# A change to a kernel

A Trainium2 kernel in raw Bass. Each change is traced through the code before it is run; then its result is given, and at the end why.

## The inputs

From the reference program:

~~~python
kernel_name = 'mk_lm_tower_d1_tok_ids256_r4_c5d1f5'
~~~

The reference program's inputs, by name, type and shape:

~~~text
x: int32 [2, 2048]
L0_tok_a_n: float32 [50257, 64]
L0_tok_b_n: float32 [50257, 64]
L0_tok_rule_transform: float32 [100, 64, 64]
L0_tok_token_rules: int32 [50257]
L0_tok_proj_w: float32 [64, 64]
L0_tok_proj_b: float32 [64]
L0_attn_key_matrices: float32 [8, 64, 64]
L0_attn_query_matrices: float32 [8, 64, 64]
L0_attn_value_in_matrices: float32 [8, 64, 64]
L0_attn_value_out_matrices: float32 [8, 64, 64]
L0_ffn_Wq_pk: float32 [64, 512]
L0_ffn_pk_keys: float32 [2, 64, 8, 32]
L0_ffn_Wq: float32 [64, 512]
L0_ffn_keys_table: float32 [32768, 64]
L0_ffn_values_table: float32 [32768, 64]
L0_ffn_Wo: float32 [512, 64]
~~~

## The kernel

This version passes the check below. Parts that the changes do not touch are left out, as marked.

~~~python
import math
from contextlib import ExitStack
import numpy as np
import concourse.bass as bass
from concourse import mybir
F32 = mybir.dt.float32
BF16 = mybir.dt.bfloat16
I32 = mybir.dt.int32
U32 = mybir.dt.uint32
ALU = mybir.AluOpType
ACT = mybir.ActivationFunctionType
AX = mybir.AxisListType.X
P = 128
BANK = 512
BLK = BANK // P
EPS = 1e-5
LOWEST = -3.0e38
TOPK = 16
RSQRT_SEED = 0x5F3759DF
ROUND = 1.5 * 2.0**23
def two_pi_parts():
    c1 = np.float32(6.28125)
    c2 = np.float32(np.floor((2 * math.pi - float(c1)) * 2.0**26) / 2.0**26)
    c3 = np.float32(2 * math.pi - float(c1) - float(c2))
    return float(c1), float(c2), float(c3)
def staircase():
    runs, at = [], 0
    for a in range(TOPK):
        n = TOPK // (a + 1)
        if runs and runs[-1][2] == n:
            runs[-1][1] += 1
        else:
            runs.append([a, 1, n, at])
        at += n
    return runs, at
def lm_block(nc, x, a_n, b_n, rule_transform, token_rules, proj_w, proj_b, key_m, query_m, vin_m,
             vout_m, wq_pk, pk_keys, wq, keys_table, values_table, wo, out):
    NB, S = x.shape
    T = S // P
    VOCAB, D = a_n.shape
    H = key_m.shape[0]
    PAIRS = H // 2
    NRULES = rule_transform.shape[0]
    RC = NRULES // 2
    MG = 5
    RG = RC // MG
    NKEYS = pk_keys.shape[1]
    ROWS = keys_table.shape[0]
    HROWS = ROWS // H
    NP = 2 * H
    RUNS, NC = staircase()
    SLOTS = 4
    EQH = 2
    LEAD = 3
    RING = LEAD + 1
    GT = 4
    CODE = 2 * ROWS
    assert CODE * NC < 2**24
    RS = RG // 5
    assert H == 8 and RG == 5 * RS and H // EQH == 4
    assert D == 64 and NKEYS == D and NRULES % (2 * MG) == 0
    kv_table = nc.dram_tensor("kv_table", [ROWS, 2 * D], F32, kind="Internal").ap()
    plan = [("embed", 0), ("rows", 0)]
    def plan_front(t):
        if t < T:
            if (t + 1) % GT == 0 and t + 1 < T:
                plan.append(("embed", (t + 1) // GT))
            plan.append(("front", t))
    for t in range(LEAD):
        plan_front(t)
        plan.append(("choice", t))
    for t in range(T):
        if t:
            plan.append(("back", t - 1))
        plan_front(t + LEAD)
    plan.append(("back", T - 1))
    chosen_in_back = lambda t: t + LEAD if t + LEAD < T else None
    heads_at = {}
    for t in range(T):
        if t == 0:
            places = [("front", LEAD - 1, h) for h in (1, 3, 5, 7)] + [("front", LEAD, h) for h in (1, 3, 5, 7)]
        elif t + LEAD < T:
            places = [("back", t - 1, h) for h in (2, 3, 5, 7)] + [("front", t + LEAD, h) for h in (0, 3, 6, 7)]
        elif t < T - 1:
            places = [("back", t - 1, h) for h in range(H)]
        else:
            places = [("back", t - 1, h) for h in (1, 3, 5, 7)] + [("back", t, h) for h in (3, 3, 5, 5)]
        for h in range(H):
            heads_at.setdefault(places[h], []).append((t, h))
    order = [(1 if what == "front" else 2, t) for what, t in plan if what in ("front", "back")]
    n_chunks = lambda t: (t + BLK) // BLK
    first_chunk, first_head, CHUNKS = {}, {}, 0
    for n, at in enumerate(order):
        first_chunk[at], first_head[at] = CHUNKS, n * H
        CHUNKS += H * n_chunks(at[1])
    with ExitStack() as ctx:
        def sb(name, shape, dt=F32):
            return ctx.enter_context(nc.sbuf_tensor(name, shape, dt))
        def sem(name):
            return ctx.enter_context(nc.semaphore(name))
        k2T = sb("k2T", [P, PAIRS, S])
        v2 = sb("v2", [P, T, H, D + 1])
        x1T = sb("x1T", [P, S])
        x1 = sb("x1", [P, T, D + 1])
        e_a = sb("e_a", [P, 2, GT, D])
        e_b = sb("e_b", [P, 2, GT, D])
        quotient = sb("quotient", [P, T])
        rule_of = sb("rule_of", [P, T])
        ids = sb("ids", [P, T], I32)
        rule_i = sb("rule_i", [P, 2, GT], I32)
        rules = sb("rules", [P, RC, D])
        M1 = sb("M1", [P, H * D])
        WX1 = sb("WX1", [D + 1, H, D + 1])
        WX2 = sb("WX2", [D + 1, H, D + 1])
        A = sb("A", [P, NP * NKEYS])
        Wq = sb("Wq", [P, H * D])
        projT = sb("projT", [P, 2 * D])
        projb = sb("projb", [P, 1])
        ident = sb("ident", [P, P])
        ident_bf = sb("ident_bf", [P, P], BF16)
        mask = sb("mask", [P, P], BF16)
        half = sb("half", [P, 1])
        head_row = sb("head_row", [P, H, TOPK])
        place = sb("place", [P, NC])
        freq = sb("freq", [P, D])
        angular = sb("angular", [P, D])
        fT = sb("fT", [P, P])
        base2 = sb("base2", [P, P])
        rule_row = sb("rule_row", [P, P])
        masked = sb("masked", [P, 2, MG, P])
        h0 = sb("h0", [P, D])
        hT = sb("hT", [D, P])
# ... lines 133 to 153 left out
        G = sb("G", [P, SLOTS, TOPK, 2 * D])
# ... lines 155 to 163 left out
        bank = [ctx.enter_context(nc.psum_tensor(f"bank{i}", [P, BANK], F32)) for i in range(8)]
        SB, TB, VB, FB = bank[0:4], bank[4], bank[5:7], bank[7]
        trig = masked[:].rearrange("p a b c -> p (a b c)")[:, 0:4 * GT * D].rearrange("p (n t f) -> p n t f", n=4, f=D)
        scores_pk = work[:, 0:NP * NKEYS].rearrange("p (n k) -> p n k", k=NKEYS)
        raw = lambda n, width: k2T[0:D, n // 4, (n % 4) * 512:(n % 4) * 512 + width]
        rawK, rawQ, rawVin, rawVout, rawWpk, rawPk, rawProj = (raw(n, 512) for n in range(7))
        KT, QT, VinT = (k2T[0:D, 2, n * 512:(n + 1) * 512] for n in range(3))
# ... lines 171 to 200 left out
        with nc.Block() as setup:
            @setup.sync
            def _(sp):
                def load(dst, src):
                    sp.dma_start(dst, src).then_inc(s_wload, 16)
# ... lines 206 to 221 left out
            def _(pool):
                steps = [0]
                def step(ins):
                    steps[0] += 1
                    ins.then_inc(s_pool, 1)
                    pool.wait_ge(s_pool, steps[0])
# ... lines 228 to 239 left out
                step(nc.gpsimd.iota(freq[:], pattern=[[1, D]], base=1, channel_multiplier=0,
                               allow_small_or_imprecise_dtypes=True))
                step(nc.gpsimd.tensor_scalar(place[:], place[:], float(CODE), None, ALU.mult))
                nc.gpsimd.memset(half[D:P, :], -1.0).then_inc(s_const, 1)
            @setup.scalar
# ... lines 245 to 293 left out
            def _(dve):
                for zero in (M1[D:P, :], A[D:P, :], Wq[D:P, :], projT[D:P, :], fT[D:P, :], q1[:], q2[:], WX1[:], WX2[:]):
                    last = nc.vector.memset(zero, 0.0)
                last.then_inc(s_cleared, 1)
                dve.wait_ge(s_cleared, 1)
                nc.vector.memset(WX1[D:D + 1, :, D:D + 1], 1.0)
                nc.vector.memset(WX2[D:D + 1, :, D:D + 1], 1.0)
                nc.vector.memset(pkD, 0.0).then_inc(s_zero, 1)
                nc.vector.memset(x1[:, :, D:D + 1], 1.0)
                nc.vector.memset(v2[:, :, :, D:D + 1], 1.0)
        def batch(b):
            with nc.Block() as block:
                @block.sync
                def _(sp):
                    x_tiles = x.rearrange("b (t p) -> b p t", p=P)
                    out_tiles = out.rearrange("b (t p) e -> b t p e", p=P)
                    with nc.allow_non_contiguous_dma(reason="one id for each partition"):
                        sp.dma_start(ids[:], x_tiles[bass.ds(b, 1), :, :].rearrange("o p t -> p (o t)")).then_inc(s_ids, 16)
                    for t in range(T):
                        sp.wait_ge(s_h, order.index((2, t)) + 1)
                        sp.dma_start(out_tiles[bass.ds(b, 1), t, :, :].rearrange("o p e -> p (o e)"),
                                     obuf[:, t % 2, :]).then_inc(s_out[t % 2], 16)
                    for n in range(2):
                        sp.wait_ge(s_out[n], 16 * T // 2)
                @block.gpsimd
                def _(pool):
                    def embedding(g):
                        if g >= 2:
                            pool.wait_ge(s_fT, GT * (g - 1))
                        for j in range(GT):
                            t = g * GT + j
                            at = bass.IndirectOffsetOnAxis(ap=ids[:, t:t + 1].bitcast(U32), axis=0)
                            e = g % 2
                            pool.indirect_dma_start(e_a[:, e, j, :], None, a_n, at).then_inc(s_emb[e], 16)
                            pool.indirect_dma_start(e_b[:, e, j, :], None, b_n, at).then_inc(s_emb[e], 16)
                            pool.indirect_dma_start(rule_i[:, e, j:j + 1], None, token_rules.unsqueeze(1), at).then_inc(s_emb[e], 16)
                    pool.wait_ge(s_ids, 16)
                    embedding(0)
                    embedding(1)
                    pool.wait_ge(s_table, 32)
                    for t in range(T):
                        g = (t + LEAD + 1) // GT
                        if (t + LEAD + 1) % GT == 0 and 2 <= g < T // GT:
                            embedding(g)
                        pool.wait_ge(s_row, t + 1)
                        for h in range(H):
# ... lines 340 to 342 left out
                            for r in range(TOPK):
                                c = h * TOPK + r
                                pool.indirect_dma_start(
                                    G[:, n % SLOTS, r, :], None, kv_table,
                                    bass.IndirectOffsetOnAxis(ap=row_u[:, t % RING, c:c + 1], axis=0),
                                ).then_inc(s_g[n % SLOTS], 16)
# ... lines 349 to 354 left out
                def _(act):
                    def attention(att, t):
                        g0, n0, n = first_chunk[att, t], first_head[att, t], n_chunks(t)
                        widths = [min(BLK, t + 1 - BLK * c) * P for c in range(n)]
                        total = H * n
                        def copy_probsT(k):
                            g, width = g0 + k, widths[k % n]
                            act.wait_ge(s_tr, g + 1)
                            if g >= 2:
                                act.wait_ge(s_pv, g - 1)
                            nc.scalar.copy(probsT[:, g % 2, 0:width], TB[:, 0:width]).then_inc(s_pt, 1)
                        def copy_zT(h):
                            act.wait_ge(s_pv, g0 + (h + 1) * n)
                            if n0 + h >= 2:
                                act.wait_ge(s_y, n0 + h - 1)
                            nc.scalar.copy(zT[:, h % 2, :], VB[h % 2][0:D + 1, 0:P]).then_inc(s_zTs, 1)
                        def new_keys(k):
                            if att == 2 and k < total and k % (2 * n) == 0:
                                copy_pair(t, k // (2 * n), g0 + k)
                        for k in range(min(4, total)):
                            new_keys(k)
                        for k in range(total + 2):
                            if n > 1 and 1 <= k <= total:
                                copy_probsT(k - 1)
                            if k < total:
                                h, c, g = k // n, k % n, g0 + k
                                if c == 0:
                                    beside(att, t, h)
                                    act.wait_ge(s_max, n0 + h + 1)
                                if g >= 4:
                                    act.wait_ge(s_tr, g - 3)
                                nc.scalar.activation(probs[:, g % 4, 0:widths[c]], SB[g % 4][:, 0:widths[c]], ACT.Exp,
                                                     bias=nmax[:, h:h + 1]).then_inc(s_exp, 1)
                            if n == 1 and 1 <= k <= total:
                                copy_probsT(k - 1)
                            new_keys(k + 4)
                            if k >= 2 and (k - 1) % n == 0:
                                copy_zT((k - 1) // n - 1)
                    def copy_pair(t, c, g):
                        act.wait_ge(s_comb, t * H + 2 * c + 2)
                        hs = slice(2 * c, 2 * c + 2)
                        nc.scalar.copy(k_rows[:, c * P:(c + 1) * P].rearrange("p (h f) -> p h f", f=D),
                                       kv[:, hs, 0:D]).then_inc(s_ks, 1)
                        nc.scalar.copy(v2[:, t, hs, 0:D], kv[:, hs, D:2 * D]).then_inc(s_vs, 1)
                        act.wait_ge(s_kT, t * PAIRS + c + 1)
                        nc.scalar.copy(k2T[:, c, t * P:(t + 1) * P], SB[g % 4][:, 0:P]).then_inc(s_kTs, 1)
                    def embed(g):
                        act.wait_ge(s_angle, g + 1)
                        nc.scalar.activation(trig[:, 2:4, :, :], trig[:, 2:4, :, :], ACT.Sin).then_inc(s_trig, 1)
                    def row_step(t, step):
                        done = t + 1
                        if step == 0:
                            act.wait_ge(s_fT, done)
                            nc.scalar.copy(fT[0:D, :], FB[0:D, 0:P]).then_inc(s_fTs, 1)
                        elif step == 1:
                            act.wait_ge(s_base, done)
                            if t:
                                act.wait_ge(s_mask, t * RG)
                            nc.scalar.activation(base2[:], FB[:, P:2 * P], ACT.Identity, bias=projb[:, 0:1])
                            nc.scalar.activation(rule_row[:], FB[:, 2 * P:3 * P], ACT.Identity,
                                                 bias=half[:, 0:1]).then_inc(s_bases, 1)
                        elif step == 7:
                            act.wait_ge(s_ruled, done * RG)
                            nc.scalar.copy(hT[:], FB[0:D, 0:P]).then_inc(s_hTs, 1)
                    def rows_end(t):
                        act.wait_ge(s_xT, t + 1)
                        nc.scalar.copy(x1T[:, t * P:(t + 1) * P], FB[:, 2 * P:3 * P]).then_inc(s_xTs, 1)
                    def choice_step(t, step):
                        if step == 4:
                            act.wait_ge(s_fd, t + 1)
                            w = weight[:, t % RING, :, :]
                            nc.scalar.activation(w, w, ACT.Exp).then_inc(s_fe, 1)
                    def beside(att, t, h):
                        if att == 1 and t + 1 < T:
                            row_step(t + 1, h)
                        if att == 2 and chosen_in_back(t) is not None:
                            choice_step(chosen_in_back(t), h)
                    def front(t):
                        done = t + 1
                        act.wait_ge(s_q1, done)
                        for r in range(2):
                            rows = slice(r * D, (r + 1) * D)
                            last = nc.scalar.copy(q1[rows, r:H:2, :], FB[rows, :].rearrange("p (c q) -> p c q", q=P))
                        last.then_inc(s_q1s, 1)
                        attention(1, t)
                        if t + 1 < T:
                            rows_end(t + 1)
                        act.wait_ge(s_x2T, done)
                        nc.scalar.copy(x2T[:], FB[:, 0:P]).then_inc(s_x2Ts, 1)
                        act.wait_ge(s_sim, done)
                        if t:
                            act.wait_ge(s_row, t)
                        for n in range(2):
                            last = nc.scalar.copy(work[:, n * BANK:(n + 1) * BANK], SB[n][:, :])
                        last.then_inc(s_sims, 1)
                        act.wait_ge(s_q2, done)
                        nc.scalar.mul(qT2[:, t % RING, :, :], FB[:, :].rearrange("p (c q) -> p c q", q=P),
                                      float(D) ** -0.5).then_inc(s_q2s, 1)
                    def back(t):
                        act.wait_ge(s_q2s, t + 1)
                        for r in range(2):
                            rows = slice(r * D, (r + 1) * D)
                            last = nc.scalar.copy(q2[rows, r:H:2, :], qT2[rows, t % RING, :, :])
                        last.then_inc(s_q2p, 1)
                        attention(2, t)
                    for what, t in plan:
                        if what == "embed":
                            embed(t)
                        elif what == "rows":
                            for step in range(H):
                                row_step(t, step)
                            rows_end(t)
                        elif what == "choice":
                            for step in range(H):
                                choice_step(t, step)
                        elif what == "front":
                            front(t)
                        elif what == "back":
                            back(t)
                @block.tensor
                def _(pe):
                    def attention(att, t):
                        g0, n0, n = first_chunk[att, t], first_head[att, t], n_chunks(t)
                        blocks = [min(BLK, t + 1 - BLK * c) for c in range(n)]
                        total = H * n
                        def scores(k):
                            h, c, g = k // n, k % n, g0 + k
                            if g >= 4:
                                pe.wait_ge(s_exp, g - 3)
                            if att == 2 and k % (2 * n) == 0:
                                pair = h // 2
                                pe.wait_ge(s_ks, t * PAIRS + pair + 1)
                                nc.tensor.transpose(SB[g % 4][:, 0:P], k_rows[:, pair * P:(pair + 1) * P],
                                                    ident[:]).then_inc(s_kT, 1)
                                pe.wait_ge(s_vs, t * PAIRS + pair + 1)
                                pe.wait_ge(s_kTs, t * PAIRS + pair + 1)
                            keys = slice(c * BANK, c * BANK + blocks[c] * P)
                            q = (q1 if att == 1 else q2)[:, h, :]
                            k_all = x1T[:, keys] if att == 1 else k2T[:, h // 2, keys]
                            diagonal = c == n - 1
                            last = nc.tensor.matmul(SB[g % 4][:, 0:blocks[c] * P], q, k_all, start=True, stop=not diagonal)
                            if diagonal:
                                last = nc.tensor.matmul(SB[g % 4][:, (blocks[c] - 1) * P:blocks[c] * P], ident_bf[:],
                                                        mask[:], start=False, stop=True)
                            last.then_inc(s_qk, 1)
                        def transposes(k):
                            g = g0 + k
                            pe.wait_ge(s_exp, g + 1)
                            if g >= 1:
                                pe.wait_ge(s_pt, g)
                            for j in range(blocks[k % n]):
                                last = nc.tensor.transpose(TB[:, j * P:(j + 1) * P],
                                                           probs[:, g % 4, j * P:(j + 1) * P], ident[:])
                            last.then_inc(s_tr, 1)
                        def weigh_values(k):
                            h, c, g = k // n, k % n, g0 + k
                            pe.wait_ge(s_pt, g + 1)
                            if c == 0 and n0 + h >= 2:
                                pe.wait_ge(s_acc, n0 + h - 1)
                            for j in range(blocks[c]):
                                at = c * BLK + j
                                v = x1[:, at, :] if att == 1 else v2[:, at, h, :]
                                last = nc.tensor.matmul(VB[h % 2][0:D + 1, 0:P], v, probsT[:, g % 2, j * P:(j + 1) * P],
                                                        start=at == 0, stop=at == t)
                            last.then_inc(s_pv, 1)
                        def project(h):
                            pe.wait_ge(s_zTs, n0 + h + 1)
                            nc.tensor.matmul(VB[h % 2][:, 0:D + 1], zT[:, h % 2, :], (WX1 if att == 1 else WX2)[:, h, :],
                                             start=True, stop=True).then_inc(s_y, 1)
                        for k in range(min(4, total)):
                            scores(k)
                        for k in range(total + 2):
                            values_first = n > 1 and k % n == 0
                            if values_first and k:
                                weigh_values(k - 1)
                            if k < total:
                                if k % n == 0 and att == 1 and t + 1 < T:
                                    row_step(t + 1, k // n)
                                transposes(k)
                            if k + 4 < total:
                                scores(k + 4)
                            if 1 <= k <= total and not values_first:
                                weigh_values(k - 1)
                            if k >= 2 and (k - 1) % n == 0:
                                project((k - 1) // n - 1)
                        pe.wait_ge(s_h, order.index((att, t)) + 1)
                    def row_step(t, step):
                        done = t + 1
                        if step == 0:
                            if t % GT == 0:
                                pe.wait_ge(s_four, t // GT + 1)
                            nc.tensor.transpose(FB[0:D, 0:P], e_a[:, t // GT % 2, t % GT, :], ident[:]).then_inc(s_fT, 1)
                        elif step == 1:
                            pe.wait_ge(s_fTs, done)
                            nc.tensor.matmul(FB[:, P:2 * P], projT[:], fT[:], start=True, stop=True)
                            nc.tensor.matmul(FB[:, 2 * P:3 * P], rule_of[:, t:t + 1].to_broadcast([P, P]), ident[:],
                                             start=True, stop=True).then_inc(s_base, 1)
                        elif step < 7:
                            for g in range((step - 2) * RS, (step - 1) * RS):
                                pe.wait_ge(s_mask, t * RG + g + 1)
                                for j in range(MG):
                                    c = g * MG + j
                                    last = nc.tensor.matmul(FB[0:D, 0:P], rules[:, c, :], masked[:, g % 2, j, :],
                                                            start=c == 0, stop=c == RC - 1)
                                last.then_inc(s_ruled, 1)
                        elif step == 7:
                            pe.wait_ge(s_hTs, done)
                            nc.tensor.transpose(FB[:, P:P + D], hT[:], ident[0:D, 0:D]).then_inc(s_h0, 1)
                    def rows_end(t):
                        pe.wait_ge(s_xd, t + 1)
                        nc.tensor.transpose(FB[:, 2 * P:3 * P], xd[:].rearrange("p r f -> p (r f)"), ident[:]).then_inc(s_xT, 1)
                        pe.wait_ge(s_xTs, t + 1)
                    def front(t):
                        done = t + 1
                        for c in range(PAIRS):
                            last = nc.tensor.matmul(FB[:, c * P:(c + 1) * P], M1[:, c * P:(c + 1) * P],
                                                    x1T[:, t * P:(t + 1) * P], start=True, stop=True)
                        last.then_inc(s_q1, 1)
                        pe.wait_ge(s_q1s, done)
                        attention(1, t)
                        if t + 1 < T:
                            rows_end(t + 1)
                        pe.wait_ge(s_x2, done)
                        nc.tensor.transpose(FB[:, 0:P], xd[:].rearrange("p r f -> p (r f)"), ident[:]).then_inc(s_x2T, 1)
                        pe.wait_ge(s_x2Ts, done)
                        for n in range(2):
                            last = nc.tensor.matmul(SB[n][:, :], x2T[:], A[:, n * BANK:(n + 1) * BANK], start=True, stop=True)
                        last.then_inc(s_sim, 1)
                        for c in range(PAIRS):
                            last = nc.tensor.matmul(FB[:, c * P:(c + 1) * P], Wq[:, c * P:(c + 1) * P], x2T[:],
                                                    start=True, stop=True)
                        last.then_inc(s_q2, 1)
                        pe.wait_ge(s_sims, done)
                        pe.wait_ge(s_q2s, done)
                    def back(t):
                        pe.wait_ge(s_q2p, t + 1)
                        attention(2, t)
                    for what, t in plan:
                        if what == "rows":
                            for step in range(H):
                                row_step(t, step)
                            rows_end(t)
                        elif what == "front":
                            front(t)
                        elif what == "back":
                            back(t)
                @block.vector
                def _(dve):
                    steps = [0]
                    def link(ins):
                        steps[0] += 1
                        ins.then_inc(s_dve, 1)
                        dve.wait_ge(s_dve, steps[0])
                    V = nc.vector
                    def divide_ids():
                        f, qa, qb, r = (work[:, n * T:(n + 1) * T] for n in range(4))
                        r0 = quotient[:]
                        inv = float(np.float32(1.0) / np.float32(VOCAB))
                        hi, lo = float(VOCAB // 256 * 256), float(VOCAB % 256)
                        dve.wait_ge(s_ids, 16)
                        link(V.tensor_copy(f, ids[:]))
                        link(V.tensor_scalar(r0, f, inv, None, ALU.mult))
                        link(V.tensor_scalar(qa.bitcast(I32), r0.bitcast(I32), -4096, None, ALU.bitwise_and))
                        link(V.tensor_tensor(qb, r0, qa, ALU.subtract))
                        link(V.scalar_tensor_tensor(r, qa, -hi, f, ALU.mult, ALU.add))
                        link(V.scalar_tensor_tensor(r, qa, -lo, r, ALU.mult, ALU.add))
                        link(V.scalar_tensor_tensor(r, qb, -hi, r, ALU.mult, ALU.add))
                        link(V.scalar_tensor_tensor(r, qb, -lo, r, ALU.mult, ALU.add))
                        link(V.scalar_tensor_tensor(r0, r, inv, r0, ALU.mult, ALU.add))
                        link(V.tensor_scalar(angular[:], freq[:], float(np.float32(2.0 * math.pi)), None, ALU.mult))
                    def embed(g):
                        shape = [P, GT, D]
# ... lines 627 to 629 left out
                        link(V.tensor_scalar(k, ang, 1.0 / (2.0 * math.pi), ROUND, ALU.mult, ALU.add))
                        link(V.tensor_scalar(k, k, ROUND, None, ALU.subtract))
                        for c in two_pi_parts():
                            link(V.scalar_tensor_tensor(ang, k, -c, ang, ALU.mult, ALU.add))
# ... lines 634 to 643 left out
                    def layernorm_scale(src):
                        v, y, u = rs[:, 0:1], rs[:, 1:2], rs[:, 2:3]
                        link(V.bn_stats(stats[:], src))
                        link(V.bn_aggr(meanvar[:], stats[:]))
                        link(V.tensor_scalar(v, meanvar[:, 1:2], EPS, None, ALU.add))
                        link(V.tensor_scalar(u.bitcast(I32), v.bitcast(I32), 1, None, ALU.logical_shift_right))
                        link(V.tensor_scalar(y.bitcast(I32), u.bitcast(I32), -1.0, float(RSQRT_SEED), ALU.mult, ALU.add))
                        for _ in range(3):
                            link(V.tensor_scalar(u, y, y, v, ALU.mult, ALU.mult))
                            link(V.tensor_scalar(u, u, -0.5, 1.5, ALU.mult, ALU.add))
                            link(V.tensor_tensor(y, y, u, ALU.mult))
                    def combine_at(stage, tile, place):
                        for t, h in heads_at.get((stage, tile, place), ()):
                            n = t * H + h
                            slot = n % SLOTS
                            uses = len(range(slot, T * H, SLOTS))
                            if t:
                                dve.wait_ge(s_ks, (t - 1) * PAIRS + h // 2 + 1)
                                dve.wait_ge(s_vs, (t - 1) * PAIRS + h // 2 + 1)
                            dve.wait_ge(s_g[slot], 256 * (n // SLOTS + 1))
                            w = weight[:, t % RING, h, :]
                            acc = kv[:, h, :]
                            for r in range(TOPK):
                                if r == 0:
                                    last = V.tensor_scalar(acc, G[:, slot, 0, :], w[:, 0:1], None, ALU.mult)
                                else:
                                    link(last)
                                    last = V.scalar_tensor_tensor(acc, G[:, slot, r, :], w[:, r:r + 1], acc, ALU.mult, ALU.add)
                            last.then_inc(s_comb, 1)
                    def attention(att, t):
                        g0, n0, n = first_chunk[att, t], first_head[att, t], n_chunks(t)
                        widths = [min(BLK, t + 1 - BLK * c) * P for c in range(n)]
                        before, total = (h0[:], h1[:, t % RING, :]) if att == 1 else (h1[:, t % RING, :], obuf[:, t % 2, :])
                        def add(h):
                            dve.wait_ge(s_y, n0 + h + 1)
                            y = VB[h % 2]
                            link(V.reciprocal(rec[:, h % 2:h % 2 + 1], y[:, D:D + 1]))
                            last = V.scalar_tensor_tensor(total, y[:, 0:D], rec[:, h % 2:h % 2 + 1],
                                                          total if h else before, ALU.mult, ALU.add)
                            last.then_inc(s_acc, 1)
                            dve.wait_ge(s_acc, n0 + h + 1)
                        for h in range(H + 2):
                            if h < H:
                                for c in range(n):
                                    g = g0 + h * n + c
                                    dve.wait_ge(s_qk, g + 1)
                                    dst = nmax[:, h:h + 1] if n == 1 else mx[:, h % 2, c:c + 1]
                                    last = V.tensor_reduce(dst, SB[g % 4][:, 0:widths[c]], AX, ALU.max, negate=n == 1)
                                if n > 1:
                                    link(last)
                                    last = V.tensor_reduce(nmax[:, h:h + 1], mx[:, h % 2, 0:n], AX, ALU.max, negate=True)
                                last.then_inc(s_max, 1)
                            if att == 1 and t + 1 < T and h <= H:
                                row_step(t + 1, h)
                            if att == 2 and chosen_in_back(t) is not None and h < H:
                                choice_step(chosen_in_back(t), h)
                            combine_at("front" if att == 1 else "back", t, h)
                            if h >= 2:
                                add(h - 2)
                        nc.vector.sem_inc(s_h, 1)
                    def top8(values, largest, index, rank, n):
                        ranks = slice(rank, rank + 8)
                        for j in range(n):
                            last = V.max(largest[:, j, ranks], values[:, j, :])
                        link(last)
                        for j in range(n):
                            last = V.max_index(index[:, j, ranks], largest[:, j, ranks], values[:, j, :])
                        if rank + 8 < TOPK:
                            for j in range(n):
                                last = V.match_replace(values[:, j, :], largest[:, j, ranks], values[:, j, :], LOWEST)
                        link(last)
                    def row_step(t, step):
                        done = t + 1
                        if 1 <= step < 6:
                            dve.wait_ge(s_bases, done)
                            for g in range((step - 1) * RS, step * RS):
                                if t * RG + g >= 2:
                                    dve.wait_ge(s_ruled, t * RG + g - 1)
                                for j in range(MG):
                                    last = V.scalar_tensor_tensor(masked[:, g % 2, j, :], rule_row[:],
                                                                  2.0 * (g * MG + j), base2[:], ALU.is_equal, ALU.mult)
                                last.then_inc(s_mask, 1)
                        elif step == 8:
                            dve.wait_ge(s_h0, done)
                            link(V.tensor_copy(h0[:], FB[:, P:P + D]))
                            layernorm_scale(h0[:])
                            V.tensor_scalar(xd[:], h0[:].unsqueeze(1).to_broadcast([P, 2, D]), meanvar[:, 0:1],
                                            rs[:, 1:2], ALU.subtract, ALU.mult)
                            V.tensor_scalar(x1[:, t, 0:D], h0[:], meanvar[:, 0:1], rs[:, 1:2],
                                            ALU.subtract, ALU.mult).then_inc(s_xd, 1)
                    def front(t):
                        attention(1, t)
                        h = h1[:, t % RING, :]
                        layernorm_scale(h)
                        if t + 1 < T:
                            dve.wait_ge(s_xT, t + 2)
                        V.tensor_scalar(xd[:], h.unsqueeze(1).to_broadcast([P, 2, D]), meanvar[:, 0:1], rs[:, 1:2],
                                        ALU.subtract, ALU.mult).then_inc(s_x2, 1)
                    def choice_step(t, step):
                        done = t + 1
                        w = weight[:, t % RING, :, :]
                        if step == 0:
                            dve.wait_ge(s_sims, done)
                            top8(scores_pk, sv, si, 0, NP)
                        elif step == 1:
                            top8(scores_pk, sv, si, 8, NP)
                            s0, s1, i0, i1 = sv[:, 0:H, :], sv[:, H:NP, :], si[:, 0:H, :], si[:, H:NP, :]
                            link(V.scalar_tensor_tensor(jrow[:], i1, float(NKEYS), head_row[:], ALU.mult, ALU.add))
                            for a, rows, n, at in RUNS:
                                for dst, left, right in ((cand, s0, s1), (cand_row, i0, jrow)):
                                    if rows == 1:
                                        o, l, r = (dst[:, :, at:at + n], left[:, :, a:a + 1].to_broadcast([P, H, n]),
                                                   right[:, :, 0:n])
                                    else:
                                        shape = [P, H, rows, n]
                                        o = dst[:, :, at:at + rows * n].rearrange("p h (a b) -> p h a b", b=n)
                                        l = left[:, :, a:a + rows].unsqueeze(3).to_broadcast(shape)
                                        r = right[:, :, 0:n].unsqueeze(2).to_broadcast(shape)
                                    last = V.tensor_tensor(o, l, r, ALU.add)
                            link(last)
                            link(V.tensor_tensor(cand_row[:], cand_row[:], place[:].unsqueeze(1).to_broadcast([P, H, NC]),
                                                 ALU.add))
                        elif step == 2:
                            top8(cand, fv, fpos, 0, H)
                        elif step == 3:
                            top8(cand, fv, fpos, 8, H)
                            V.tensor_tensor(w, fv[:], fv[:, :, 0:1].to_broadcast([P, H, TOPK]), ALU.subtract).then_inc(s_fd, 1)
                            link(V.tensor_scalar(fcode[:], fpos[:], float(CODE), None, ALU.mult))
                        else:
                            hs = slice((step - 4) * EQH, (step - 3) * EQH)
                            far = work[:].rearrange("p (h r c) -> p h r c", h=EQH, c=NC)
                            shape = [P, EQH, TOPK, NC]
                            link(V.tensor_tensor(far, cand_row[:, hs, :].unsqueeze(2).to_broadcast(shape),
                                                 fcode[:, hs, :].unsqueeze(3).to_broadcast(shape), ALU.subtract))
                            link(V.tensor_reduce(fcode[:, hs, :], far, AX, ALU.min, apply_absolute_value=True))
                        if step == 7:
                            dve.wait_ge(s_fe, done)
                            link(V.tensor_reduce(wsum[:], w, AX, ALU.add))
                            link(V.reciprocal(wsum[:], wsum[:]))
                            link(V.tensor_tensor(w, w, wsum[:].unsqueeze(2).to_broadcast([P, H, TOPK]), ALU.mult))
                            V.tensor_copy(row_u[:, t % RING, :], fcode[:].rearrange("p h r -> p (h r)")).then_inc(s_row, 1)
                    def back(t):
                        if t >= 2:
                            dve.wait_ge(s_out[t % 2], 16 * (t // 2))
                        attention(2, t)
                    divide_ids()
                    for what, t in plan:
                        if what == "embed":
                            embed(t)
                        elif what == "rows":
                            for step in range(H + 1):
                                row_step(t, step)
                        elif what == "choice":
                            for step in range(H):
                                choice_step(t, step)
                        elif what == "front":
                            front(t)
                        elif what == "back":
                            back(t)
        with nc.Fori(0, NB) as b:
            batch(b)
            nc.all_engine_barrier(sems_to_clear=batch_sems)
_INS = ["x", "L0_tok_a_n", "L0_tok_b_n", "L0_tok_rule_transform", "L0_tok_token_rules", "L0_tok_proj_w",
# ... lines 807 to 809 left out
def kernel(**inputs):
# ... lines 811 to 816 left out
    for name in _INS:
        a = _np.ascontiguousarray(inputs[name])
        arrays[f"in_{name}"] = a
        args.append(nc.dram_tensor(f"in_{name}", a.shape, _mybir.dt.from_np(a.dtype), kind="ExternalInput").ap())
    b, s = inputs["x"].shape
    out = nc.dram_tensor("out_rows", (b, s, inputs["L0_tok_a_n"].shape[1]), _mybir.dt.float32, kind="ExternalOutput").ap()
    lm_block(nc, *args, out)
    r = _run(nc, [arrays], core_ids=[0])
    return r.results[0]["out_rows"]
~~~

## The check

Each version is built for the chip and then run in the instruction-level simulator with its race detector on. The run must end, and the outputs must be finite and agree with the reference within bounds. A version can fail by a data race, a semaphore race, a deadlock, NaN or inf, wrong values, a read of memory that it has not written, or a refusal by the build. The simulator fills memory that was never written with NaN and refuses most reads of bytes that still belong to an earlier tile.

## Change 1, to the kernel above

~~~diff
--- before.py
+++ after.py
@@ -57,10 +57,12 @@
     CODE = 2 * ROWS
     assert CODE * NC < 2**24
     RS = RG // 5
+    assert LEAD == 3 and T > 2 * LEAD
     assert H == 8 and RG == 5 * RS and H // EQH == 4
     assert D == 64 and NKEYS == D and NRULES % (2 * MG) == 0
     kv_table = nc.dram_tensor("kv_table", [ROWS, 2 * D], F32, kind="Internal").ap()
     plan = [("embed", 0), ("rows", 0)]
+    rows_beside = lambda t: 0 < t and t + 1 < T
     def plan_front(t):
         if t < T:
             if (t + 1) % GT == 0 and t + 1 < T:
@@ -69,18 +71,29 @@
     for t in range(LEAD):
         plan_front(t)
         plan.append(("choice", t))
+        if t == 0:
+            plan.append(("rows", 1))
     for t in range(T):
         if t:
             plan.append(("back", t - 1))
         plan_front(t + LEAD)
     plan.append(("back", T - 1))
-    chosen_in_back = lambda t: t + LEAD if t + LEAD < T else None
+    def choice_beside(att, t, head):
+        if head % 2 == 0 and att == 2 and t + LEAD < T:
+            return t + LEAD, head // 2
+        if head % 2 == 0 and (att == 1 and t > LEAD or att == 2 and t == T - LEAD):
+            return (t - 1 if att == 1 else T - 1), H // 2 + head // 2
     heads_at = {}
     for t in range(T):
         if t == 0:
-            places = [("front", LEAD - 1, h) for h in (1, 3, 5, 7)] + [("front", LEAD, h) for h in (1, 3, 5, 7)]
+            places = ([("front", 1, h) for h in (5, 7)] + [("front", 2, h) for h in (1, 2, 4, 6)] +
+                      [("front", 3, h) for h in (1, 3)])
+        elif t == 1:
+            places = ([("front", 3, h) for h in (5, 7)] + [("back", 0, h) for h in (1, 5)] +
+                      [("front", 4, h) for h in (1, 3, 5, 7)])
         elif t + LEAD < T:
-            places = [("back", t - 1, h) for h in (2, 3, 5, 7)] + [("front", t + LEAD, h) for h in (0, 3, 6, 7)]
+            places = ([("back", t - 1, h) for h in (1, 3, 5, 7)] +
+                      [("front", t + LEAD, h) for h in (1, 3, 5, 7)])
         elif t < T - 1:
             places = [("back", t - 1, h) for h in range(H)]
         else:
@@ -425,10 +438,10 @@
                             w = weight[:, t % RING, :, :]
                             nc.scalar.activation(w, w, ACT.Exp).then_inc(s_fe, 1)
                     def beside(att, t, h):
-                        if att == 1 and t + 1 < T:
+                        if att == 1 and rows_beside(t):
                             row_step(t + 1, h)
-                        if att == 2 and chosen_in_back(t) is not None:
-                            choice_step(chosen_in_back(t), h)
+                        if att == 2 and h == 7 and t + LEAD < T:
+                            choice_step(t + LEAD, 4)
                     def front(t):
                         done = t + 1
                         act.wait_ge(s_q1, done)
@@ -437,7 +450,7 @@
                             last = nc.scalar.copy(q1[rows, r:H:2, :], FB[rows, :].rearrange("p (c q) -> p c q", q=P))
                         last.then_inc(s_q1s, 1)
                         attention(1, t)
-                        if t + 1 < T:
+                        if rows_beside(t):
                             rows_end(t + 1)
                         act.wait_ge(s_x2T, done)
                         nc.scalar.copy(x2T[:], FB[:, 0:P]).then_inc(s_x2Ts, 1)
@@ -528,7 +541,7 @@
                             if values_first and k:
                                 weigh_values(k - 1)
                             if k < total:
-                                if k % n == 0 and att == 1 and t + 1 < T:
+                                if k % n == 0 and att == 1 and rows_beside(t):
                                     row_step(t + 1, k // n)
                                 transposes(k)
                             if k + 4 < total:
@@ -572,7 +585,7 @@
                         last.then_inc(s_q1, 1)
                         pe.wait_ge(s_q1s, done)
                         attention(1, t)
-                        if t + 1 < T:
+                        if rows_beside(t):
                             rows_end(t + 1)
                         pe.wait_ge(s_x2, done)
                         nc.tensor.transpose(FB[:, 0:P], xd[:].rearrange("p r f -> p (r f)"), ident[:]).then_inc(s_x2T, 1)
@@ -693,10 +706,10 @@
                                     link(last)
                                     last = V.tensor_reduce(nmax[:, h:h + 1], mx[:, h % 2, 0:n], AX, ALU.max, negate=True)
                                 last.then_inc(s_max, 1)
-                            if att == 1 and t + 1 < T and h <= H:
+                            if att == 1 and rows_beside(t) and h <= H:
                                 row_step(t + 1, h)
-                            if att == 2 and chosen_in_back(t) is not None and h < H:
-                                choice_step(chosen_in_back(t), h)
+                            if h < H and choice_beside(att, t, h):
+                                choice_step(*choice_beside(att, t, h))
                             combine_at("front" if att == 1 else "back", t, h)
                             if h >= 2:
                                 add(h - 2)
@@ -735,7 +748,7 @@
                         attention(1, t)
                         h = h1[:, t % RING, :]
                         layernorm_scale(h)
-                        if t + 1 < T:
+                        if rows_beside(t):
                             dve.wait_ge(s_xT, t + 2)
                         V.tensor_scalar(xd[:], h.unsqueeze(1).to_broadcast([P, 2, D]), meanvar[:, 0:1], rs[:, 1:2],
                                         ALU.subtract, ALU.mult).then_inc(s_x2, 1)
~~~

### Trace

1. Hunks in order.
- Assert: `LEAD == 3 and T > 2 * LEAD`. New lambda `rows_beside = 0 < t and t + 1 < T`.
- Plan: `("rows", 1)` is added after choice 0. `choice_beside` replaces `chosen_in_back`, and splits the choice of a tile between a back and a later front.
- `heads_at`: new places for tiles 0, 1 and the middle tiles. It decides when DVE combines into `kv`, with s_g, s_ks, s_vs, s_comb.
- ACT `beside`: row steps skip front 0, and the Exp on `weight` (s_fd, s_fe) moves to head 7 of back.
- ACT, PE and DVE `front`/`attention`: the rows of tile 1 leave front 0 (FB, xd, h0, s_xT).
- DVE attention: `choice_step(*choice_beside(att, t, h))`, touching `work`, `fcode`, `cand_row`, `weight`, `row_u`.

2. The assert. `raw` reaches column 3*512+512 = 2048 of `k2T`, so S is at least 2048 and T at least 16. T > 6 holds.

3. The plan by hand: embed 0, rows 0, front 0, choice 0, rows 1, front 1, choice 1, front 2, choice 2, embed 1, front 3, back 0, front 4, back 1, front 5, and so on. The end is front T-1, back T-4, back T-3, back T-2, back T-1. Front 3 comes from `plan_front(t + LEAD)` at t = 0, where `if t:` appends no back. So front 3 precedes back 0 on every engine.

4. Does moving rows 1 out of front 0 disturb FB, xd or h0? PE ends front 0 with `pe.wait_ge(s_sims, done)` and `pe.wait_ge(s_q2s, done)`, so FB has been copied before the transpose of row 1 writes it. xd is read by the x2 transpose. The x2T copy, sims and choice 0 follow it, and DVE passed `dve.wait_ge(s_sims, done)` in choice 0 before rewriting xd. h0 is last read by head 0 of front 0, completed under s_acc. ACT runs front 0, choice 0, rows 1; its Exp waits on s_fd, which DVE raises in choice 0. No cycle. In front 0, DVE skips `s_xT >= 2`, and row 1 raises it later. In front 1 rows 2 run beside, needing s_xT 3, which `rows_end(2)` raises. This closes.

5. Does the choice split cover each step once? Back 0 heads 0, 2, 4, 6 give (3, 0..3). Front 4 satisfies `t > LEAD` and gives (3, 4..7). Back 1 gives (4, 0..3), and front 5 gives (4, 4..7). Back T-4 gives (T-1, 0..3), and back T-3 gives (T-1, 4..7). Tiles 0 to 2 are in the plan. Each is complete, in order.

6. Can `work` be overwritten while a choice is pending? ACT in front 4 copies sims under `act.wait_ge(s_row, t)`, s_row >= 4. DVE's step 7 for tile 3 raises s_row to 4 at head 6 of front 4. The order holds. Embed now falls between the two halves of a choice (back 3, embed 2, front 7); its buffers at lines 627 to 629 and 634 to 643 are left out, so no claim is made about them.

7. ACT's Exp at head 7 of back t waits for s_fd of t+3. DVE raises it in step 3 at head 6 of back t, before its head 7 maximum. ACT reaches that wait having served heads up to 6, and DVE at head 6 needs only qk of head 6 and earlier y values. No cycle arises from this wait.

8. Places of tile 0: front 1 (5, 7), front 2 (1, 2, 4, 6), front 3 (1, 3) for heads 0 to 7. Gathers need s_row 1, raised in standalone choice 0. With t = 0, `if t:` skips the s_ks and s_vs waits. s_comb reaches 8 in front 3 at h = 3. Fine.

9. Places of tile 1: `("front", 3, h) for h in (5, 7)` hold heads 0 and 1, then `("back", 0, h) for h in (1, 5)` hold heads 2 and 3, then front 4. The destination is `acc = kv[:, h, :]`, which has no tile index. So head 0 of tile 1 must follow the copy of tile 0's pair 0. `combine_at` says so: `if t: dve.wait_ge(s_ks, (t - 1) * PAIRS + h // 2 + 1)`. With t = 1, h = 0 this is s_ks >= 1.

10. Who raises s_ks? Only `copy_pair` in the printed code: `nc.scalar.copy(k_rows...).then_inc(s_ks, 1)`. It is called by `new_keys`, guarded by `att == 2`. The first such call is `copy_pair(0, 0, ...)` in back 0 on ACT. By step 3, ACT reaches back 0 only after finishing front 3.

11. Can ACT finish front 3 while DVE is held at h = 5? In DVE's `attention(1, 3)`, iteration h = 5 raises s_max for head 5, runs row_step, then enters `combine_at("front", 3, 5)` and blocks on s_ks >= 1. The increment of s_max for head 6 comes in iteration h = 6. ACT in front 3, with n = n_chunks(3) = 7 // 4 = 1, meets at head 6 `act.wait_ge(s_max, n0 + h + 1)`. That value never comes. ACT therefore never leaves front 3, `copy_pair` never runs, and s_ks stays 0 in the first trip. PE waits as well, at s_exp for head 6. DVE waits on ACT, and ACT on DVE.

12. Could an earlier value of s_ks satisfy the wait? In the first batch trip no back has run. Back 0 is the first place in the plan where a pair is copied. The previous placement had tile 1 start at ("back", 0, 2), when ACT had already begun back 0 and copied pair 0 through `for k in range(min(4, total)): new_keys(k)`. The move to front 3 removes that property.

13. Remaining places. Tile 2: back 1 (1, 3, 5, 7), then front 5. Its waits s_ks >= 5, 5, 6, 6 are fed by copy_pair(1, 0) and (1, 1) before back 1's head loop. For heads 4 to 7 in front 5 the needed values are 7 and 8, raised in back 1. The rings: tile 4's `weight` slot 0 is rewritten in back 1, after tile 0's last combine in front 3; `row_u` is rewritten later still. Only tile 1's first two heads lie before the back they depend on.

14. Weighing. The cycle of steps 9 to 11 needs no special timing: the program order of DVE and ACT fixes it in the first trip of the batch loop. Nothing earlier in front 0 to front 3 shows an unordered access in the printed lines. The hidden embed buffers matter only if embed touches state that a split choice keeps live, and the first such embed lies after the stop. The forecast is a hang in front 3, with DVE waiting for s_ks >= 1 and ACT for the maximum of head 6.

Verdict before the run: it deadlocks (chance of passing: 3 in 100).

### Result

The version deadlocked.

~~~text
DeadlockException: Deadlock detected!
simulate(): machine quiescent with 5 timeline(s) still parked — deadlock:
  Core 0: ACT waits for DVE, DVE waits for ACT.
  The program has branches, so an instruction said to be still to come may never run.
  Core 0: ACT is stuck at I-7129 (EventSemaphore, just before kernel.py:399): max_ready (Sem130) is 30 and must be >= 31. DVE I-22126 (TensorReduce, kernel.py:704) adds 1 on each pass of its loop, and DVE is stuck in that loop at I-23578; 255 more instructions would add to it.
  Core 0: DVE is stuck at I-23578 (EventSemaphore, just before kernel.py:681): k_rows_copied (Sem157) is 0 and must be >= 1. ACT I-7171 (TensorCopy, kernel.py:409) would add 1, but comes 27 instructions after I-7129, where ACT is stuck; 63 more instructions would add to it.
  Core 0: PE is stuck at I-12547 (EventSemaphore, just before kernel.py:519): probs_ready (Sem131) is 30 and must be >= 31. ACT I-6800 (Activation, kernel.py:399) adds 1 on each pass of its loop, and ACT is stuck in that loop at I-7129; 639 more instructions would add to it.
  Core 0: SP is stuck at I-34310 (FusedRegOps, just before kernel.py:327): residual_added (Sem141) is 3 and must be >= 5. DVE I-22181 (EventSemaphore, just before kernel.py:659) adds 1 on each pass of its loop, and DVE is stuck in that loop at I-23578; 31 more instructions would add to it.
  ... the rest is left out
~~~

## Trying a fix

Steps 9 to 12 found it: DVE's `k_rows_copied` 0, needing 1, is step 11's `s_ks` wait; ACT's `max_ready` 30, needing 31, is its head 6. Tile 1's first pair must follow back 0's copy; the general branch places it there, so the special branch goes.

~~~diff
--- before.py
+++ after.py
@@ -89,7 +89,4 @@
             places = ([("front", 1, h) for h in (5, 7)] + [("front", 2, h) for h in (1, 2, 4, 6)] +
                       [("front", 3, h) for h in (1, 3)])
-        elif t == 1:
-            places = ([("front", 3, h) for h in (5, 7)] + [("back", 0, h) for h in (1, 5)] +
-                      [("front", 4, h) for h in (1, 3, 5, 7)])
         elif t + LEAD < T:
             places = ([("back", t - 1, h) for h in (1, 3, 5, 7)] +
~~~

Tile 1 now gets heads 0 to 3 in back 0 at 1, 3, 5, 7 and the rest in front 4. ACT copies pairs 0 and 1 before back 0's head loop and pairs 2 and 3 within it, so every `s_ks` and `s_vs` wait is fed. Tile 1 still finishes before back 1 copies it. The left-out embed buffers, used between the halves of a choice, remain the main risk of a second fault. Chance of passing: 85 in 100.

The patched version passed the check.

The pass confirms that the cycle is gone in the simulator; the patched version was not run on a chip. The patch cures the fault by placement and leaves the guard as it was. It gives up the two tile 1 combines in front 3 and moves heads 2 and 3 to places 5 and 7 of back 0. Heads 4 to 7 keep their front 4 places. By step 13, no other tile's combine was placed before the back whose copies it waits for.

## Why change 1 failed

The deciding rule comes from the code: each engine's program reaches the increment only past a wait that the other must release. Before the change, plan order protected these lines, since tile 1's first combine shared back 0 with the copy it needs, and ACT copies that pair before its head loop. A chip would hang too (not run); the Trainium skill's page on debugging hangs lists unsatisfiable semaphore waits among the usual causes.

The trace in hindsight. The forecast of a hang was right, and by the real cause: steps 9 to 11 decided it. The patched version keeps the new rows and choice placements of steps 4, 5 and 7, and its pass shows that they do not themselves deadlock in the simulator. Step 6 left the hidden embed lines open; the pass settles that doubt for the simulator only. The trace named no second fault, and none showed.

To carry over. When work behind a semaphore wait is moved earlier in an engine's program, or the increments it needs are moved later, find the increment that brings the semaphore to the awaited count, and check that it can be reached without anything the waiting engine does after the wait.
